# A change to a kernel

A Trainium2 kernel in raw Bass. Each change is traced through the code before it is run; then its result is given, and at the end why.

## The inputs

From the reference program:

~~~python
kernel_name = 'mk_gnn_resnorm_d2_gnn_r32_7c126a'
~~~

The reference program's inputs, by name, type and shape:

~~~text
x: float32 [3125, 128]
src: int32 [53125]
dst: int32 [53125]
edge_type_32: int32 [53125]
edge_weight1: float32 [53125, 1]
L0_gnn_W: float32 [128, 128]
L0_gnn_b: float32 [128]
L0_gnn_gamma: float32 [128]
L0_gnn_beta: float32 [128]
L1_gnn_weight: float32 [8, 128, 128]
L1_gnn_w_comp: float32 [32, 8]
L1_gnn_bias_param: float32 [128]
~~~

## The kernel

This version passes the check below. Parts that the changes do not touch are left out, as marked.

~~~python
from contextlib import ExitStack
import concourse.bass as bass
import numpy as np
from concourse import mybir
F32 = mybir.dt.float32
BF16 = mybir.dt.bfloat16
FP16 = mybir.dt.float16
I32 = mybir.dt.int32
ALU = mybir.AluOpType
ACT = mybir.ActivationFunctionType
AX_X = mybir.AxisListType.X
P = 128
EPS = 1e-5
def gnn_kernel(nc, x, src, dst, etype, eweight, w0, b0, gamma, beta, w1, wcomp, b1, out, xs_dram, x1_dram):
    N, D = x.shape
    E = src.shape[0]
    K = w1.shape[0]
    R = wcomp.shape[0]
    assert D == P
    UNIT = 32
    TILES = -(-E // (UNIT * P)) * UNIT
    HB = -(-N // P)
    NTAIL = N - (HB - 1) * P
    NPAD = HB * P
    WIN = 12
    LAST_BASE = NPAD - WIN
    PASSES = -(-N // WIN) + 1
    KEYS = HB * WIN
    BATCH = 18
    GB = 8
    NB = TILES // (BATCH + GB)
    SPAN = BATCH + GB
    BW = BATCH * WIN
    TG = -(-TILES // P)
    TLAST = TILES - (TG - 1) * P
    FULL_ROWS = E // P - (TG - 1) * P
    REST = E % P
    HALF = 8
    RING = 2 * HALF
    QUAD = 4
    NQ = RING // QUAD
    RINGS = TILES // RING
    PICKS = (HALF - 1, RING - 2)
    STEPS = RINGS + 1
    GROUPS = P // R
    GT = TILES // GROUPS
    CT = 8
    CHUNKS = GT // CT
    CW = CT * GROUPS * K
    TYPE_SLOTS = 3
    EARLY = 7
    X1_PARTS = 3
    QH = -(-HB // 4)
    ADD_STEPS = 13
    assert HB == 4 * (QH - 1) + 1
    assert NQ == 4 and RINGS * RING == TILES and (TILES - RING + PICKS[1] + 1) * P <= E
    assert PICKS[0] // QUAD == 1 and PICKS[1] // QUAD == 3 and len(PICKS) == 2
    assert NB * SPAN == TILES and NB % 2 == 0
    assert GT % CT == 0 and CW <= 512 and TLAST == 32 and 0 < REST
    with ExitStack() as ctx:
        def sb(name, shape, dt):
            return ctx.enter_context(nc.sbuf_tensor(name, shape, dt))
        def ps(name, shape, dt=F32):
            return ctx.enter_context(nc.psum_tensor(name, shape, dt))
        def sem(name):
            return ctx.enter_context(nc.semaphore(name))
# ... lines 67 to 76 left out
        X = sb("X", [P, HB, D], F32)
# ... lines 78 to 106 left out
        OHS = 2 * BATCH
        stage0 = sb("stage0", [P, 2, 2, BATCH], F32)
        sum0 = sb("sum0", [P, NPAD], F32)
        late = sb("late", [P, NPAD + K * RING * WIN], F32)
        sum1 = late[:, 0:NPAD]
        def inside(space, at, dt, *dims):
            words = -(-int(np.prod(dims)) * (4 if dt in (F32, I32) else 2) // 4)
            assert at + words <= space.shape[1]
            names = "abcd"[:len(dims)]
            view = space[:, at:at + words].bitcast(dt).rearrange(
                f"p ({' '.join(names)}) -> p {' '.join(names)}", **dict(zip(names, dims)))
            return view, at + words
        Xparts = sb("Xparts", [P, HB, 3, D], BF16)
        Xp = [Xparts[:, :, i, :] for i in range(3)]
        G0w, at = inside(late, 0, F32, 2 * GB, 3 * D // 2)
        G0, at = inside(late, 0, BF16, 2 * GB, 3, D)
        idx0 = sb("idx0", [P, 2, GB], I32)
        ohw0 = sb("ohw0", [P, 2, GB, WIN], BF16)
        oh_src = sb("oh_src", [P, OHS, P], BF16)
        keys_room = sb("keys_room", [P, OHS * KEYS // 2], F32)
# ... lines 127 to 132 left out
        ITEMS = TG * WIN
        hist_lo = oh_key[:, :, :].rearrange("p s k -> p (s k)")[:, 0:ITEMS * P].rearrange("p (q n) -> p q n", n=P)
        Y_all = sb("Y", [P, HB * D], F32)
        Y = Y_all[:, :].rearrange("p (h f) -> p h f", h=HB)
# ... lines 137 to 140 left out
        is_node, at = inside(sum0, 0, BF16, WIN, TG, P)
        room = sb("room", [P, max((TYPE_SLOTS + 2) * CT * P, BATCH * WIN * HB)], F32)
        types, at = inside(room, 0, I32, TYPE_SLOTS, CT * P)
        oh_type, at = inside(room, at, BF16, 2, CT * P)
        counts, at = inside(room, 0, BF16, 2, HB, BW)
        S, at = inside(room, 0, F32, RING, K, WIN)
# ... lines 147 to 172 left out
        z_ps = [ps(f"z_ps{i}", [P, 512]) for i in range(2)]
        misc = [ps(f"misc{i}", [P, 512]) for i in range(2)]
        coef_ps = [z_ps[0], ring_ps[3]]
        xT_ps = [misc[0], z_ps[1]]
        back_ps = [misc[0], misc[1], z_ps[0], z_ps[1]]
        s_iota = sem("s_iota")
        s_const = sem("s_const")
# ... lines 180 to 188 left out
        s_loop = sem("s_loop")
# ... lines 190 to 206 left out
        s_cnt = sem("s_cnt")
        s_z = sem("s_z")
        s_zadd = sem("s_zadd")
        s_turn = sem("s_turn")
# ... lines 211 to 231 left out
        s_relu = sem("s_relu")
        s_g0 = [sem(f"s_g0_{i}") for i in range(2 * GB)]
        s_stagei = sem("s_stagei")
        s_g0free = sem("s_g0free")
# ... lines 236 to 245 left out
        s_x1d = sem("s_x1d")
        s_ohpick = sem("s_ohpick")
        s_pick = sem("s_pick")
        s_picked = sem("s_picked")
        s_wparts = sem("s_wparts")
        s_merge = sem("s_merge")
        s_bnorm = sem("s_bnorm")
        s_dbcmm = sem("s_dbcmm")
        s_xbeta = sem("s_xbeta")
        s_froot = sem("s_froot")
        s_fshift = sem("s_fshift")
        def passes(eng):
            eng.wait_ge(s_prep, 1)
            return eng.value_load(npass_i[0:1, 0:1], min_val=1, max_val=PASSES)
        halves = (slice(0, (HB + 1) // 2), slice((HB + 1) // 2, HB))
        def four(q):
            hs = slice(4 * q, min(4 * q + 4, HB))
            return hs, slice(hs.start * P, hs.stop * P)
        def block_rows(h):
            return P if h < HB - 1 else NTAIL
        def edges_by_tile(a):
            full = (TG - 1) * P * P
            return (a[0:full].rearrange("(g t p) -> t g p", t=P, p=P),
                    a[full:full + FULL_ROWS * P].rearrange("(t p) -> t p", p=P),
                    a[full + FULL_ROWS * P:E].rearrange("(t p) -> t p", t=1))
        def load_types(eng, c):
            for g in range(GROUPS):
                e0 = (g * GT + c * CT) * P
                n = min(CT * P, E - e0)
                eng.dma_start(types[g * R:(g + 1) * R, c % TYPE_SLOTS, 0:n],
                              etype[e0:e0 + n].partition_broadcast(R)).then_inc(s_types[c % TYPE_SLOTS], 16)
        block = ctx.enter_context(nc.Block())
        @block.sync
        def _(sp):
            def load_edges(tile, a, signal):
                main, rows, rest = edges_by_tile(a)
                sp.dma_start(tile[:, 0:TG - 1, :], main).then_inc(signal, 16)
                sp.dma_start(tile[0:FULL_ROWS, TG - 1, :], rows).then_inc(signal, 16)
                sp.dma_start(tile[FULL_ROWS:FULL_ROWS + 1, TG - 1, 0:REST], rest).then_inc(signal, 16)
            sp.wait_ge(s_pad, 2)
            load_edges(dst_ti, dst, s_ldst)
            load_edges(src_ti, src, s_lsrc)
            load_edges(ew_t, eweight.rearrange("e o -> (e o)"), s_lew)
            for c in range(TYPE_SLOTS, CHUNKS):
                sp.wait_ge(s_oht, c - TYPE_SLOTS + 1)
                load_types(sp, c)
            words = Xparts[:, :, :, :].rearrange("p h i f -> p h (i f)").bitcast(F32)
            sp.wait_ge(s_act, 4)
            sp.wait_ge(s_xs, 5)
            mid = halves[0].stop
            sp.dma_start(xs_dram[0:mid * P, :].rearrange("(h p) f -> p h f", p=P),
                         words[:, 0:mid, :]).then_inc(s_xsst, 16)
            sp.wait_ge(s_xs, 6)
            sp.dma_start(xs_dram[mid * P:(HB - 1) * P, :].rearrange("(h p) f -> p h f", p=P),
                         words[:, mid:HB - 1, :]).then_inc(s_xsst, 16)
            sp.dma_start(xs_dram[(HB - 1) * P:N, :], words[0:NTAIL, HB - 1, :]).then_inc(s_xsst, 16)
            stride = RING * P
            for n, tile in enumerate(PICKS):
                e0 = tile * P
                last = e0 + (RINGS - 1) * stride
                sp.dma_start(picks_i[0:RINGS - 1, n, :], src[e0:last].rearrange("(r x) -> r x", x=stride)[:, 0:P]
                             ).then_inc(s_lpick, 16)
                sp.dma_start(picks_i[RINGS - 1:RINGS, n, :], src[last:last + P].rearrange("(r x) -> r x", r=1)
                             ).then_inc(s_lpick, 16)
                sp.dma_start(picks_i[RINGS:RINGS + 1, n, :], src[e0:e0 + P].rearrange("(r x) -> r x", r=1)
                             ).then_inc(s_lpick, 16)
            for part in range(X1_PARTS):
                h0, h1 = part * (HB - 1) // X1_PARTS, (part + 1) * (HB - 1) // X1_PARTS
                sp.wait_ge(s_x1, h1)
                sp.dma_start(x1_dram[h0 * P:h1 * P, :].rearrange("(h p) f -> p h f", p=P),
                             Xs[:, h0:h1, :]).then_inc(s_x1st, 16)
            sp.wait_ge(s_x1, HB)
            sp.dma_start(x1_dram[(HB - 1) * P:N, :], Xs[0:NTAIL, HB - 1, :]).then_inc(s_x1st, 16)
            for h in range(HB):
                sp.wait_ge(s_outr, h + 1)
                n = block_rows(h)
                sp.dma_start(out[h * P:h * P + n, :], Y[0:n, h, :]).then_inc(s_out, 16)
            sp.wait_ge(s_out, 16 * HB)
        @block.gpsimd
        def _(pool):
            g = nc.gpsimd
            g.memset(wblk[:, :, :], 0.0).then_inc(s_pad, 1)
            g.memset(dst_ti[:, TG - 1, :], -1)
            g.memset(src_ti[:, TG - 1, :], 0)
            g.memset(ew_t[:, TG - 1, :], 0.0).then_inc(s_pad, 1)
            g.memset(types[:, :, :], 0).then_inc(s_pad, 1)
            g.memset(X[:, HB - 1, :], 0.0).then_inc(s_pad, 1)
            g.memset(ones[:, :], 1.0)
            g.memset(zeros[:, :], 0.0)
            g.memset(ident[:, :], 0.0).then_inc(s_iota, 1)
            pool.wait_ge(s_iota, 1)
            g.affine_select(out=ident[:, :], in_=ident[:, :], compare_op=ALU.not_equal, fill=1.0, base=0,
                            pattern=[[-1, P]], channel_multiplier=1)
            g.memset(eps_c[:, :], EPS)
            imprecise = dict(allow_small_or_imprecise_dtypes=True)
            g.iota(iota_row[:, :], [[1, P]], base=0, channel_multiplier=0, **imprecise)
            g.iota(iota_keys[:, :], [[1, KEYS]], base=1, channel_multiplier=0, **imprecise)
            g.iota(node_id[:, :], [[P, HB]], base=0, channel_multiplier=1, **imprecise)
            g.iota(iota_blk[:, :], [[1, HB]], base=0, channel_multiplier=0, **imprecise)
            g.iota(iota_win[:, :], [[1, WIN]], base=0, channel_multiplier=0, **imprecise)
            g.iota(win_ends[:, :], [[WIN, PASSES]], base=WIN, channel_multiplier=0, **imprecise)
            g.iota(part_id[:, :], [[0, 1]], base=0, channel_multiplier=1).then_inc(s_const, 1)
            pool.wait_ge(s_lwc, 16 * GROUPS)
            rest = wblk[:, :, :].rearrange("p g k -> p (g k)")
            for k in range(3):
                g.tensor_copy(wparts[:, k, :], rest).then_inc(s_wparts, 1)
                pool.wait_ge(s_wparts, 2 * k + 1)
                if k < 2:
                    g.tensor_tensor(rest, rest, wparts[:, k, :], ALU.subtract).then_inc(s_wparts, 1)
                    pool.wait_ge(s_wparts, 2 * k + 2)
            pool.wait_ge(s_relid, 1)
            for c in range(CHUNKS):
                pool.wait_ge(s_types[c % TYPE_SLOTS], 16 * GROUPS * (c // TYPE_SLOTS + 1))
                if c >= 2:
                    pool.wait_ge(s_cmm, c - 1)
                g.tensor_scalar(oh_type[:, c % 2, :], types[:, c % TYPE_SLOTS, :], rel_id[:, :], None,
                                ALU.is_equal).then_inc(s_oht, 1)
            n_pass = passes(pool)
            def stage_keys(w, m, b):
                pool.wait_ge(s_oh, (w * NB + m + 1) * BATCH)
                pool.sem_inc(s_turn)
                g.tensor_copy(stage0[:, b, :, :], keylo[:, :, bass.ds(m * SPAN, BATCH)]).then_inc(s_stage0, 1)
            def gather0(w, m, b):
                pool.wait_ge(s_stagei, w * NB + m + 1)
                pool.sem_inc(s_turn)
                for j in range(GB):
                    q = b * GB + j
                    g.indirect_dma_start(G0w[:, q, :], None, xs_dram[:, :],
                                         bass.IndirectOffsetOnAxis(ap=idx0[:, b, j:j + 1], axis=0)
                                         ).then_inc(s_g0[q], 16)
            pool.wait_ge(s_key, 1)
            stage_keys(0, 0, 0)
            stage_keys(0, 1, 1)
            pool.wait_ge(s_xs, 6)
            g.memset(sum0b, 0.0).then_inc(s_zero, 1)
            with pool.Fori(0, n_pass) as w:
                pool.wait_ge(s_xsst, 48)
                pool.sem_inc(s_turn)
                with pool.Fori(0, NB // 2 - 1) as i:
                    for b in range(2):
                        gather0(w, i * 2 + b, b)
                        stage_keys(w, i * 2 + (2 + b), b)
                gather0(w, NB - 2, 0)
                gather0(w, NB - 1, 1)
                pool.wait_ge(s_key, w + 2)
                pool.sem_inc(s_turn)
                stage_keys(w + 1, 0, 0)
                stage_keys(w + 1, 1, 1)
            g.memset(picks[:, :, :, :], 0.0).then_inc(s_picks, 1)
            pool.wait_ge(s_xs, 2)
            pool.wait_ge(s_lw, 16 * 6)
            g.tensor_tensor(X[:, :, :], X[:, :, :], beta_all[:, :].unsqueeze(1).to_broadcast([P, HB, D]),
                            ALU.add).then_inc(s_xbeta, 1)
            pool.wait_ge(s_cev, CHUNKS)
            pool.wait_ge(s_ew, 1)
            g.tensor_tensor(coef[:, :, :], coef[:, :, :], ew[:, :].unsqueeze(2).to_broadcast([P, TILES, K]),
                            ALU.mult).then_inc(s_coef, 1)
            pool.wait_ge(s_x1st, 16 * (X1_PARTS + 1))
            with pool.Fori(0, n_pass) as w:
                with pool.Fori(0, TILES // RING) as i:
                    for b in range(2):
                        pool.wait_ge(s_stage1, w * (TILES // HALF) + i * 2 + b + 1)
                        pool.sem_inc(s_turn)
                        for j in range(HALF):
                            q = b * HALF + j
                            if q in PICKS:
                                continue
                            g.indirect_dma_start(G[:, q, :], None, x1_dram[:, :],
                                                 bass.IndirectOffsetOnAxis(ap=idx[:, b, j:j + 1], axis=0)
                                                 ).then_inc(s_g[q], 16)
        @block.scalar
        def _(act):
            a = nc.scalar
            act.wait_ge(s_pad, 1)
            for g in range(GROUPS):
                act.dma_start(wblk[g * R:(g + 1) * R, g, :], wcomp).then_inc(s_lwc, 16)
            act.wait_ge(s_pad, 3)
            for c in range(TYPE_SLOTS):
                load_types(act, c)
            act.dma_start(X[:, 0:HB - 1, :],
                          x[0:(HB - 1) * P, :].rearrange("(h p) f -> p h f", p=P)).then_inc(s_lx, 16)
            act.dma_start(W0[:, :], w0).then_inc(s_lw, 16)
            act.dma_start(W1[:, :, :], w1.rearrange("k f o -> f k o")).then_inc(s_lw, 16)
            act.dma_start(beta_all[:, :], beta.partition_broadcast(P)).then_inc(s_lw, 16)
            with nc.allow_non_contiguous_dma("three vectors, once"):
                for vec, tile in ((b0, b0_col), (gamma, gamma_col), (b1, b1_col)):
                    act.dma_start(tile[:, :], vec.rearrange("(o u) -> o u", u=1)).then_inc(s_lw, 16)
            act.wait_ge(s_pad, 4)
            act.dma_start(X[0:NTAIL, HB - 1, :], x[(HB - 1) * P:N, :]).then_inc(s_lx, 16)
            def w_out(chunks):
                for c in chunks:
                    act.wait_ge(s_cmm, c + 1)
                    part = slice(c * CT, (c + 1) * CT)
                    a.copy(coef[:, :, :].rearrange("p (g t) k -> p g t k", g=GROUPS)[:, :, part, :],
                           coef_ps[c % 2][:, 0:CW].rearrange("p (t g k) -> p g t k", g=GROUPS, k=K)
                           ).then_inc(s_cev, 1)
            act.wait_ge(s_tr, 3)
            a.copy(relw[:, :], ring_ps[0][:, 0:TILES])
            a.copy(rel[:, :], ring_ps[0][:, 0:TILES]).then_inc(s_edges, 1)
            a.copy(src_i[:, TILES:TILES + RING], ring_ps[1][:, 0:RING]).then_inc(s_edges, 1)
            a.copy(src_i[:, 0:TILES], ring_ps[1][:, 0:TILES]).then_inc(s_edges, 1)
            act.wait_ge(s_tr, 4)
            a.copy(ew[:, :], ring_ps[2][:, 0:TILES]).then_inc(s_ew, 1)
            w_out(range(EARLY))
            n_pass = passes(act)
            act.wait_ge(s_histmm, n_pass * ITEMS + ITEMS)
            a.activation(dinv[:, :], misc[1][:, 0:HB], ACT.Sqrt, bias=ones[:, 0:1]).then_inc(s_deg, 1)
            w_out(range(EARLY, EARLY + 1))
            for part in range(2):
                for half, hs in enumerate(halves):
                    act.wait_ge(s_xs, part * 2 + half + 1)
                    a.copy(Xp[part][:, hs, :], (Xs, Y)[part][:, hs, :]).then_inc(s_act, 1)
                if part == 0:
                    w_out(range(EARLY + 1, CHUNKS - 1))
            for q in range(QH):
                hs, cols = four(q)
                act.wait_ge(s_xT, q + 1)
                a.copy(sum0[:, cols], xT_ps[q % 2][:, 0:cols.stop - cols.start]).then_inc(s_xTc, 1)
            w_out(range(CHUNKS - 1, CHUNKS))
            act.sem_inc(s_cnt, 4)
            def stage_tiles(w, m, b):
                act.wait_ge(s_g0free, w * NB + m + 1)
                at = m * SPAN + BATCH
                a.copy(idx0[:, b, :], src_i[:, bass.ds(at, GB)])
                a.copy(ohw0[:, b, :, :], ohw[:, bass.ds(at, GB), :]).then_inc(s_stagei, 1)
            def counts_out(w, m, b, ahead=False):
                act.wait_ge(s_z, w * NB + m + 1)
                for j in range(BATCH):
                    if ahead and j == GB + 3:
                        stage_tiles(w, m + 1, 1 - b)
                    act.wait_ge(s_cnt_mm, (w * NB + m) * BATCH + (OHS + j + 1))
                    a.copy(counts[:, b, :, j * WIN:(j + 1) * WIN],
                           ring_ps[(b * BATCH + j) % 4][:, 0:KEYS].rearrange("p (h j) -> p h j", j=WIN)
                           ).then_inc(s_cnt, 1)
            with act.Fori(0, n_pass) as w:
                act.wait_ge(s_ohw, w + 1)
                stage_tiles(w, 0, 0)
                stage_tiles(w, 1, 1)
                counts_out(w, 0, 0)
                with act.Fori(0, NB // 2 - 1) as i:
                    counts_out(w, i * 2 + 1, 1, ahead=True)
                    counts_out(w, i * 2 + 2, 0, ahead=True)
                counts_out(w, NB - 1, 1)
            for q in range(QH):
                hs, cols = four(q)
                act.wait_ge(s_dbcmm, q + 1)
                a.copy(Xs_all[:, cols], ring_ps[q % 4][:, 0:cols.stop - cols.start]).then_inc(s_dbc, 1)
            act.wait_ge(s_lw, 16 * 6)
            for q in range(QH):
                hs, cols = four(q)
                act.wait_ge(s_yev, q + 1)
                a.activation(Y_all[:, cols], Y_all[:, cols], ACT.Relu, bias=b0_col[:, :]).then_inc(s_relu, 1)
            act.wait_ge(s_picks, 3)
            a.copy(unit[:, :], ident[:, :])
            a.copy(picks[0:RINGS + 1, :, :, :], picks_hl[:, :, :, :]).then_inc(s_picks, 1)
            act.wait_ge(s_bn, 1)
            a.activation(bn_scale[:, :], bn_mv[:, 1:2], ACT.Sqrt, bias=eps_c[:, :]).then_inc(s_act, 1)
            act.wait_ge(s_bn, 2)
            for q in range(QH):
                hs, cols = four(q)
                a.activation(Y_all[:, cols], Y_all[:, cols], ACT.Identity, bias=bn_shift[:, :],
                             scale=bn_scale[:, :]).then_inc(s_bnorm, 1)
            def normalise(layer, to, made):
                for q in range(QH + 1):
                    if q < QH:
                        hs, cols = four(q)
                        act.wait_ge(s_fev, layer * QH + q + 1)
                        a.activation(rstd[:, hs], mv[:, hs, 1], ACT.Sqrt, bias=eps_c[:, :]).then_inc(s_froot, 1)
                    if q > 0:
                        act.wait_ge(s_fshift, layer * QH + q)
                        for h in range(4 * q - 4, min(4 * q, HB)):
                            a.activation(to[:, h, :], Y[:, h, :], ACT.Identity, bias=shift[:, h:h + 1],
                                         scale=rstd[:, h:h + 1]).then_inc(made, 1)
            normalise(0, Xs, s_x1)
            for b in range(2):
                a.copy(idx[:, b, :], src_i[:, b * HALF:(b + 1) * HALF]).then_inc(s_stage1, 1)
            act.wait_ge(s_x1, HB)
            act.wait_ge(s_xsst, 48)
            for part in range(2):
                for half, hs in enumerate(halves):
                    if part == 1:
                        act.wait_ge(s_x1d, half + 1)
                    a.copy(Xp[part][:, hs, :], (Xs, Y)[part][:, hs, :]).then_inc(s_x1p, 1)
            a.activation(sum1[:, :], Xs_all[:, :], ACT.Identity, bias=b1_col[:, :], scale=0.0).then_inc(s_act, 1)
            def picked_out(w, i, n):
                act.wait_ge(s_pick, (w * RINGS + i) * 2 + (n + 3))
                act.wait_ge(s_mm, w * TILES + i * RING + (PICKS[n] + 1))
                a.copy(G[:, PICKS[n], :], misc[0][:, 0:D]).then_inc(s_picked, 1)
            def sums_out(w, i, ahead=True):
                for q in range(NQ):
                    act.wait_ge(s_mm, w * TILES + i * RING + (RING + (q + 1) * QUAD))
                    if q == 0:
                        act.wait_ge(s_r, w * STEPS + i + 1)
                    a.copy(by_basis[:, :, q * QUAD * WIN:(q + 1) * QUAD * WIN].rearrange("p k (t j) -> p t k j", t=QUAD),
                           ring_ps[q][:, 0:QUAD * K * WIN].rearrange("p (t k j) -> p t k j", t=QUAD, k=K)
                           ).then_inc(s_byb, 1)
                    if q % 2 == 1:
                        t0 = i * RING + (RING + (q // 2) * HALF)
                        a.copy(idx[:, q // 2, :], src_i[:, bass.ds(t0, HALF)]).then_inc(s_stage1, 1)
                        if ahead:
                            picked_out(w, i + 1, q // 2)
            act.sem_inc(s_byb, NQ)
            act.sem_inc(s_picked, 1)
            with act.Fori(0, n_pass) as w:
                picked_out(w, 0, 0)
                picked_out(w, 0, 1)
                with act.Fori(0, RINGS - 1) as i:
                    sums_out(w, i)
                sums_out(w, RINGS - 1, ahead=False)
            normalise(1, Y, s_outr)
        @block.tensor
        def _(pe):
            t = nc.tensor
            pe.wait_ge(s_const, 1)
            pe.wait_ge(s_tab, 1)
            for k, col in ((0, base_t), (1, max_t)):
                for g in range(TG):
                    last = t.matmul(misc[k][0:1, g * P:(g + 1) * P], col[:, g:g + 1], ident[:, :],
                                    start=True, stop=True)
            last.then_inc(s_tr, 1)
            pe.wait_ge(s_lew, 48)
            pe.sem_inc(s_histmm, ITEMS)
            for k, by_tile in enumerate((rel_t, src_t, ew_t)):
                for g in range(TG):
                    n = P if g < TG - 1 else TLAST
                    last = t.transpose(ring_ps[k][:, g * P:g * P + n], by_tile[0:n, g, :], ident[0:n, 0:n])
                last.then_inc(s_tr, 1)
            def w_of_edges(chunks):
                for c in chunks:
                    pe.wait_ge(s_oht, c + 1)
                    if c >= 2:
                        pe.wait_ge(s_cev, c - 1)
                    for j in range(CT):
                        for k in range(3):
                            last = t.matmul(coef_ps[c % 2][:, j * GROUPS * K:(j + 1) * GROUPS * K],
                                            oh_type[:, c % 2, j * P:(j + 1) * P], wparts[:, k, :],
                                            start=(k == 0), stop=(k == 2))
                    last.then_inc(s_cmm, 1)
            pe.wait_ge(s_wparts, 5)
            w_of_edges(range(EARLY))
            n_pass = passes(pe)
            t.matmul(misc[1][:, 0:HB], zeros[:, :], zeros[:, 0:HB], start=True, stop=False,
                     skip_group_check=True)
            with pe.Fori(0, n_pass) as w:
                for q in range(ITEMS):
                    pe.wait_ge(s_hist, w * ITEMS + (q + 1))
                    t.matmul(misc[1][:, 0:HB], hist_lo[:, q, :], hist_blk[:, q, :],
                             start=False, stop=False, skip_group_check=True).then_inc(s_histmm, 1)
            pe.sem_inc(s_cnt_mm, OHS)
            w_of_edges(range(EARLY, CHUNKS - 1))
            pe.wait_ge(s_xs, 2)
            for q in range(-(-HB // 4)):
                if q >= 2:
                    pe.wait_ge(s_xTc, q - 1)
                for j in range(min(4, HB - 4 * q)):
                    last = t.transpose(xT_ps[q % 2][:, j * P:(j + 1) * P], Xs[:, 4 * q + j, :], ident[:, :])
                last.then_inc(s_xT, 1)
            w_of_edges(range(CHUNKS - 1, CHUNKS))
            pe.wait_ge(s_xTc, -(-HB // 4))
            pe.sem_inc(s_z, 2)
            pe.sem_inc(s_g0free, 2)
            pe.sem_inc(s_mm, RING)
            def count(m, b, j):
                if j % 4 == 0:
                    pe.wait_ge(s_oh, m * BATCH + (OHS + min(j + 4, BATCH)))
                if j % 2 == 0:
                    pe.wait_ge(s_cnt, m * BATCH + (j + 2))
                t.matmul(ring_ps[(b * BATCH + j) % 4][:, 0:KEYS], oh_src[:, b * BATCH + j, :],
                         oh_key[:, b * BATCH + j, :], start=True, stop=True).then_inc(s_cnt_mm, 1)
            def aggregate(m, b, j, turn):
                if j == 0:
                    pe.wait_ge(s_cnt, m * BATCH + (4 + BATCH))
                    pe.wait_ge(s_zadd, m * 2 + 2)
                for q in range(j * 3 * HB // BATCH, (j + 1) * 3 * HB // BATCH):
                    last = t.matmul(z_ps[b][:, 0:BW], Xp[q % 3][:, q // 3, :], counts[:, b, q // 3, :],
                                    start=(q == 0), stop=(q == 3 * HB - 1))
                if j == 0:
                    pe.wait_ge(s_stagei, m + 1)
                if j < GB:
                    pe.wait_ge(s_g0[b * GB + j], turn * 16 + 16)
                    for k in range(3):
                        gathered = t.matmul(misc[b][:, j * WIN:(j + 1) * WIN], G0[:, b * GB + j, k, :],
                                            ohw0[:, b, j, :], start=(k == 0), stop=(k == 2))
                if j == GB - 1:
                    gathered.then_inc(s_g0free, 1)
                if j == BATCH - 1:
                    last.then_inc(s_z, 1)
            def step(m, b, turn):
                count(m + 1, 1 - b, 0)
                count(m + 1, 1 - b, 1)
                for j in range(BATCH):
                    aggregate(m, b, j, turn)
                    if j + 2 < BATCH:
                        count(m + 1, 1 - b, j + 2)
            pe.wait_ge(s_cev, CHUNKS)
            pe.wait_ge(s_ew, 1)
            pe.wait_ge(s_act, 4)
            pe.wait_ge(s_xs, 6)
            with pe.Fori(0, n_pass) as w:
                for j in range(BATCH):
                    count(w * NB, 0, j)
                with pe.Fori(0, NB // 2 - 1) as i:
                    step(w * NB + i * 2, 0, w * (NB // 2) + i)
                    step(w * NB + i * 2 + 1, 1, w * (NB // 2) + i)
                turn = w * (NB // 2) + (NB // 2 - 1)
                step(w * NB + NB - 2, 0, turn)
                for j in range(BATCH):
                    aggregate(w * NB + NB - 1, 1, j, turn)
            pe.wait_ge(s_cnt, n_pass * (NB * BATCH) + 4)
            for q in range(QH):
                hs, cols = four(q)
                if q >= 4:
                    pe.wait_ge(s_dbc, q - 3)
                for j in range(hs.stop - hs.start):
                    last = t.matmul(ring_ps[q % 4][:, j * P:(j + 1) * P],
                                    dinv[:, hs.start + j:hs.start + j + 1].to_broadcast([P, P]), ident[:, :],
                                    start=True, stop=True)
                last.then_inc(s_dbcmm, 1)
            pe.wait_ge(s_lw, 16 * 6)
            pe.wait_ge(s_dbc, QH)
            for q in range(QH):
                hs, cols = four(q)
                pe.wait_ge(s_merge, q + 1)
                if q >= 4:
                    pe.wait_ge(s_yev, q - 3)
                t.matmul(ring_ps[q % 4][:, 0:cols.stop - cols.start], W0[:, :], sum0[:, cols],
                         start=True, stop=True).then_inc(s_y, 1)
            def back(layer, by_feature, ready):
                for q in range(QH):
                    hs, cols = four(q)
                    n = layer * QH + q
                    if ready:
                        pe.wait_ge(ready, q + 1)
                    if n >= 4:
                        pe.wait_ge(s_radd, n - 3)
                    for j in range(hs.stop - hs.start):
                        at = cols.start + j * P
                        last = t.transpose(back_ps[n % 4][:, j * P:(j + 1) * P], by_feature[:, at:at + P], ident[:, :])
                    last.then_inc(s_back, 1)
            back(0, Y_all, s_bnorm)
            pe.sem_inc(s_r, 1)
            def sources(i, oh_done):
                pe.wait_ge(s_ohpick, oh_done)
                for part in range(2):
                    last = t.matmul(misc[1][:, 0:2 * P], unit[:, bass.ds(i, 1)].to_broadcast([P, P]),
                                    picks[:, part, :, :].rearrange("p n e -> p (n e)"),
                                    start=(part == 0), stop=(part == 1))
                last.then_inc(s_srcs, 1)
            def pick(w, i, n, part):
                if part == 0:
                    pe.wait_ge(s_ohpick, (w * RINGS + i) * 2 + (n + 3))
                    pe.wait_ge(s_picked, (w * RINGS + i) * 2 + (n + 1))
                half = 3 * HB // 2
                for c in range(half) if part == 0 else range(half, 3 * HB):
                    last = t.matmul(misc[0][:, 0:D], oh_pick[:, n, c // 3, :], Xp[c % 3][:, c // 3, :],
                                    start=(c == 0), stop=(c == 3 * HB - 1))
                if part == 1:
                    last.then_inc(s_pick, 1)
            def tiles_of(w, i, quads, beside=False):
                for q in quads:
                    if q % 2 == 0:
                        pe.wait_ge(s_S, (w * RINGS + i) * 2 + (q // 2 + 1))
                    pe.wait_ge(s_byb, (w * RINGS + i) * NQ + (q + 1))
                    for j in range(q * QUAD, (q + 1) * QUAD):
                        if j in PICKS:
                            pe.wait_ge(s_picked, (w * RINGS + i) * 2 + (PICKS.index(j) + 2))
                        else:
                            pe.wait_ge(s_g[j], (w * RINGS + i) * 16 + 16)
                        at = (j - q * QUAD) * K * WIN
                        t.matmul(ring_ps[q][:, at:at + K * WIN], G[:, j, :],
                                 S[:, j, :, :].rearrange("p k j -> p (k j)"),
                                 start=True, stop=True).then_inc(s_mm, 1)
                    if beside:
                        if q == 2:
                            sources(i + 2, (w * RINGS + i) * 2 + 6)
                        pick(w, i + 1, q // 2, q % 2)
            def through_bases(w, i, step, quads, bank):
                pe.wait_ge(s_byb, (w * RINGS + i) * NQ + (NQ + quads.stop))
                pe.wait_ge(s_add, w * STEPS + step + 1)
                cols = slice(quads.start * QUAD * WIN, quads.stop * QUAD * WIN)
                for k in range(K):
                    last = t.matmul(z_ps[bank][:, cols], W1[:, k, :], by_basis[:, k, cols],
                                    start=(k == 0), stop=(k == K - 1))
                last.then_inc(s_r, 1)
            pe.sem_inc(s_pick, 2)
            pe.wait_ge(s_picks, 4)
            pe.wait_ge(s_radd, QH)
            sources(0, 2)
            pe.wait_ge(s_x1p, 4)
            pe.wait_ge(s_x1d, 4)
            whole, first, second = range(NQ), range(NQ // 2), range(NQ // 2, NQ)
            with pe.Fori(0, n_pass) as w:
                for n in range(2):
                    if n == 1:
                        sources(1, w * RINGS * 2 + 4)
                    for part in range(2):
                        pick(w, 0, n, part)
                with pe.Fori(0, RINGS - 1) as i:
                    tiles_of(w, i, whole, beside=True)
                    through_bases(w, i, i, whole, 0)
                tiles_of(w, RINGS - 1, first)
                through_bases(w, RINGS - 1, RINGS - 1, first, 0)
                tiles_of(w, RINGS - 1, second)
                through_bases(w, RINGS - 1, RINGS - 1, second, 1)
            pe.wait_ge(s_ohpick, n_pass * (RINGS * 2) + 4)
            pe.wait_ge(s_add, n_pass * STEPS + 1)
            back(1, sum1, None)
        @block.vector
        def _(dve):
            v = nc.vector
            class Chain:
                def __init__(self, counter):
                    self.counter, self.n = counter, 0
                def restart(self):
                    dve.sem_inc(s_turn)
                    dve.sem_clear(self.counter)
                    self.n = 0
                def done(self, ins):
                    self.n += 1
                    ins.then_inc(self.counter, 1)
                    dve.wait_ge(self.counter, self.n)
            done = Chain(s_dve).done
            loop = Chain(s_loop)
            dve.wait_ge(s_const, 1)
            done(v.tensor_scalar(part_id[:, :], part_id[:, :], R - 1, None, ALU.bitwise_and))
            v.tensor_copy(rel_id[:, :], part_id[:, :]).then_inc(s_relid, 1)
            dve.wait_ge(s_ldst, 48)
# ... lines 773 to 783 left out
            dve.wait_ge(s_tr, 1)
            v.tensor_copy(base_i[:, :], misc[0][0:1, :])
            v.tensor_copy(base_row0[:, :], misc[0][0:1, :])
            done(v.tensor_copy(base_row[:, :], misc[0][0:1, :]))
            done(v.tensor_tensor(span_row[:, :], misc[1][0:1, :], base_row[:, :], ALU.subtract))
            done(v.tensor_reduce(span_max[:, :], span_row[:, :], AX_X, ALU.max))
            done(v.tensor_scalar(win_ends[:, :], win_ends[:, :], span_max[:, :], None, ALU.is_le))
# ... lines 791 to 827 left out
            def next_windows():
                v.tensor_scalar(relw[:, :], relw[:, :], float(-WIN), None, ALU.add)
                loop.done(v.tensor_scalar(base_row[:, :], base_row[:, :], float(WIN), float(LAST_BASE),
                                          ALU.add, ALU.min))
            def next_starts():
                loop.done(v.tensor_copy(base_i[:, :], base_row[:, :]))
            def pair_starts():
                two = base_row[:, :].rearrange("p (k u) -> p k u", u=2)
                return v.scalar_tensor_tensor(base_two[:, :].unsqueeze(2), two[:, :, 1:2], 4096.0, two[:, :, 0:1],
                                              ALU.mult, ALU.add)
            def two_batches(i, b0=0, n=2):
                first = (i * 2 + b0) * SPAN
                loaded = nc.values_load_multi_w_load_instructions(
                    base_two[0:1, bass.ds(i * SPAN + b0 * SPAN // 2, n * SPAN // 2)],
                    engines=[mybir.EngineType.DVE], min_val=0, max_val=LAST_BASE * 4097,
                    skip_runtime_bounds_check_because="two starts, each clamped to 0..LAST_BASE when made")[1]
                def start(b, tile):
                    at = (b - b0) * SPAN + tile
                    value = loaded[at // 2]
                    value = (value >> 12) if at % 2 else (value & 4095)
                    return value.with_bounds(min_val=0, max_val=LAST_BASE)
                return start
            def starts(tile, n):
                return nc.values_load_multi_w_load_instructions(
                    base_i[0:1, bass.ds(tile, n)], engines=[mybir.EngineType.DVE], min_val=0, max_val=LAST_BASE,
                    skip_runtime_bounds_check_because="clamped to 0..LAST_BASE when made")[1]
            def one_hots(m, b, beside=None):
                dve.wait_ge(s_stage0, m + 1)
                dve.wait_ge(s_cnt_mm, (m + 1) * BATCH)
                for j in range(BATCH):
                    q = b * BATCH + j
                    v.tensor_scalar(oh_src[:, q, :], iota_row[:, :], stage0[:, b, 1, j:j + 1], None, ALU.is_equal)
                    v.tensor_scalar(oh_key[:, q, :], iota_keys[:, :], stage0[:, b, 0, j:j + 1], None,
                                    ALU.is_equal).then_inc(s_oh, 1)
                    if beside and j < ADD_STEPS:
                        for k in range(j * SPAN // ADD_STEPS, (j + 1) * SPAN // ADD_STEPS):
                            beside(k)
            def add_batch(w, i, b, start):
# ... lines 866 to 868 left out
                dve.sem_clear(s_loop2)
                dve.wait_ge(s_z, m + 3)
                chains = [(sum0[:, :], s_loop), (sum0b, s_loop2)]
                per_chain = SPAN // 2
                def add(n):
                    total, counter = chains[n % 2]
                    bank, j = (z_ps, n) if n < BATCH else (misc, n - BATCH)
                    at = start(b, n)
                    ins = v.tensor_tensor(total[:, bass.ds(at, WIN)], total[:, bass.ds(at, WIN)],
                                          bank[b][:, j * WIN:(j + 1) * WIN],
                                          ALU.add).then_inc(counter if n // 2 + 1 < per_chain else s_zadd, 1)
                    if n >= 2:
                        ins._wait_ge(counter, n // 2)
                return add
            def window_one_hots(tiles):
                n = tiles.stop - tiles.start
                some = [P, NB, n, WIN]
                v.tensor_tensor(ohw[:, :, :].rearrange("p (m t) j -> p m t j", m=NB)[:, :, tiles, :],
                                relw[:, :].rearrange("p (m t) -> p m t", m=NB)[:, :, tiles]
                                .unsqueeze(3).to_broadcast(some),
                                iota_win[:, :].unsqueeze(1).unsqueeze(1).to_broadcast(some),
                                ALU.is_equal).then_inc(s_ohw, 1)
            def make_keys():
                loop.restart()
                loop.done(v.tensor_scalar(valid[:, :], relw[:, :], 0.0, None, ALU.is_ge))
                v.scalar_tensor_tensor(keylo[:, 0, :], src_hi[:, :], float(WIN), relw[:, :], ALU.mult, ALU.add)
                loop.done(v.scalar_tensor_tensor(valid[:, :], relw[:, :], float(WIN - 1), valid[:, :], ALU.is_le,
                                                 ALU.mult))
                v.scalar_tensor_tensor(keylo[:, 0, :], keylo[:, 0, :], 1.0, valid[:, :], ALU.add,
                                       ALU.mult).then_inc(s_key, 1)
                window_one_hots(slice(BATCH, SPAN))
            pair_starts()
            dve.wait_ge(s_deg, 1)
# ... lines 902 to 916 left out
            for half, hs in enumerate(halves):
                dve.wait_ge(s_act, 2 + half + 1)
                v.tensor_tensor(Xp[2][:, hs, :], Y[:, hs, :], Xp[1][:, hs, :], ALU.subtract).then_inc(s_xs, 1)
            dve.sem_inc(s_zadd, 4)
            dve.sem_inc(s_oh, OHS)
            with dve.Fori(0, n_pass) as w:
                one_hots(w * NB, 0)
# ... lines 924 to 926 left out
                dve.wait_ge(s_xTc, QH)
                dve.sem_inc(s_turn)
                with dve.Fori(0, (NB - 4) // 2) as i:
                    start = two_batches(i)
# ... lines 931 to 1008 left out
            def one_hot_of_sources(w, i, n):
                dve.wait_ge(s_pick, (w * RINGS + i) * 2 + (n + 1))
                dve.wait_ge(s_srcs, w * RINGS + i + 1)
                v.tensor_tensor(oh_pick[:, n, :, :],
                                misc[1][:, n * P:(n + 1) * P].unsqueeze(1).to_broadcast([P, HB, P]),
                                node_id[:, :].unsqueeze(2).to_broadcast([P, HB, P]),
                                ALU.is_equal).then_inc(s_ohpick, 1)
            dve.wait_ge(s_y, QH)
            dve.sem_inc(s_ohpick, 2)
            for n in range(2):
                one_hot_of_sources(0, 0, n)
            v.tensor_copy(relw[:, :], rel[:, :])
            v.tensor_copy(base_row[:, :], base_row0[:, :])
            done(v.tensor_copy(base_i[:, :], base_row0[:, :]))
            dve.sem_inc(s_add, 1)
            dve.wait_ge(s_x1, HB)
            for half, hs in enumerate(halves):
# ... lines 1026 to 1030 left out
            def coefficients(w, i, b):
                t0 = i * RING + b * HALF
                dve.wait_ge(s_mm, w * TILES + t0 + HALF)
                v.tensor_tensor(
                    S[:, b * HALF:(b + 1) * HALF, :, :],
                    ohw[:, bass.ds(t0, HALF), :].unsqueeze(2).to_broadcast([P, HALF, K, WIN]),
                    coef[:, bass.ds(t0, HALF), :].unsqueeze(3).to_broadcast([P, HALF, K, WIN]),
                    ALU.mult).then_inc(s_S, 1)
# ... lines 1039 to 1053 left out
            with dve.Fori(0, n_pass) as w:
                window_one_hots(slice(0, SPAN))
                dve.wait_ge(s_ohw, n_pass + w + 2)
                dve.sem_inc(s_turn)
                for b in range(2):
                    coefficients(w, 0, b)
# ... lines 1060 to 1082 left out
_INS = ['x', 'src', 'dst', 'edge_type_32', 'edge_weight1', 'L0_gnn_W', 'L0_gnn_b', 'L0_gnn_gamma',
        'L0_gnn_beta', 'L1_gnn_weight', 'L1_gnn_w_comp', 'L1_gnn_bias_param']
_OUTS = [((3125, 128), 'float32')]
def kernel(**inputs):
# ... lines 1087 to 1092 left out
    for name in _INS:
        a = _np.ascontiguousarray(inputs[name])
        arrays[f"in_{name}_dram"] = a
        args.append(nc.dram_tensor(f"in_{name}_dram", a.shape, _mybir.dt.from_np(a.dtype), kind="ExternalInput").ap())
    for i, (shape, dtype) in enumerate(_OUTS):
        dt = _mybir.dt.from_np(_np.dtype(dtype))
        args.append(nc.dram_tensor(f"out_{i}_dram", shape, dt, kind="ExternalOutput").ap())
    args.append(nc.dram_tensor("xs_dram", (3125, 192), _mybir.dt.float32, kind="Internal").ap())
    args.append(nc.dram_tensor("x1_dram", _OUTS[0][0], _mybir.dt.float32, kind="Internal").ap())
# ... lines 1102 to 1106 left out
~~~

## The check

Each version is built for the chip and then run in the instruction-level simulator with its race detector on. The run must end, and the outputs must be finite and agree with the reference within bounds. A version can fail by a data race, a semaphore race, a deadlock, NaN or inf, wrong values, a read of memory that it has not written, or a refusal by the build. The simulator fills memory that was never written with NaN and refuses most reads of bytes that still belong to an earlier tile. The race detector takes semaphore waits and drains, with what follows from them, as order. Queue order serves between TensorE's matmuls and transposes, except in the row-tile case below; on another engine it does not order a compute instruction's write after an earlier compute instruction's read, whatever the distance. It also counts as data races, when nothing orders them, two engines on one PSUM bank and 32-partition quadrant, reads included; two matmuls from different row tiles of one tiling mode into one bank and quadrant; and two Pool instructions in which different Q7 cores both read or both write the same 16 partitions, the cores being counted from each operand's start partition. A wait on an engine's compute instruction covers its earlier compute instructions. Most reads of SBUF or PSUM bytes last written under another tensor's name are refused, padding included.

## Change 1, to the kernel above

~~~diff
--- before.py
+++ after.py
@@ -383,8 +383,8 @@
                 pool.sem_inc(s_turn)
                 with pool.Fori(0, NB // 2 - 1) as i:
                     for b in range(2):
+                        stage_keys(w, i * 2 + (2 + b), b)
                         gather0(w, i * 2 + b, b)
-                        stage_keys(w, i * 2 + (2 + b), b)
                 gather0(w, NB - 2, 0)
                 gather0(w, NB - 1, 1)
                 pool.wait_ge(s_key, w + 2)
@@ -471,12 +471,12 @@
             def counts_out(w, m, b, ahead=False):
                 act.wait_ge(s_z, w * NB + m + 1)
                 for j in range(BATCH):
-                    if ahead and j == GB + 3:
-                        stage_tiles(w, m + 1, 1 - b)
                     act.wait_ge(s_cnt_mm, (w * NB + m) * BATCH + (OHS + j + 1))
                     a.copy(counts[:, b, :, j * WIN:(j + 1) * WIN],
                            ring_ps[(b * BATCH + j) % 4][:, 0:KEYS].rearrange("p (h j) -> p h j", j=WIN)
                            ).then_inc(s_cnt, 1)
+                if ahead:
+                    stage_tiles(w, m + 1, 1 - b)
             with act.Fori(0, n_pass) as w:
                 act.wait_ge(s_ohw, w + 1)
                 stage_tiles(w, 0, 0)
@@ -619,14 +619,15 @@
                 for q in range(j * 3 * HB // BATCH, (j + 1) * 3 * HB // BATCH):
                     last = t.matmul(z_ps[b][:, 0:BW], Xp[q % 3][:, q // 3, :], counts[:, b, q // 3, :],
                                     start=(q == 0), stop=(q == 3 * HB - 1))
-                if j == 0:
+                n = j - (BATCH - 1 - GB)
+                if n == 0:
                     pe.wait_ge(s_stagei, m + 1)
-                if j < GB:
-                    pe.wait_ge(s_g0[b * GB + j], turn * 16 + 16)
+                if 0 <= n < GB:
+                    pe.wait_ge(s_g0[b * GB + n], turn * 16 + 16)
                     for k in range(3):
-                        gathered = t.matmul(misc[b][:, j * WIN:(j + 1) * WIN], G0[:, b * GB + j, k, :],
-                                            ohw0[:, b, j, :], start=(k == 0), stop=(k == 2))
-                if j == GB - 1:
+                        gathered = t.matmul(misc[b][:, n * WIN:(n + 1) * WIN], G0[:, b * GB + n, k, :],
+                                            ohw0[:, b, n, :], start=(k == 0), stop=(k == 2))
+                if n == GB - 1:
                     gathered.then_inc(s_g0free, 1)
                 if j == BATCH - 1:
                     last.then_inc(s_z, 1)
~~~

### Trace

1. The diff, hunk by hunk.
 - Pool: in the inner loop `stage_keys(w, i*2+(2+b), b)` now precedes `gather0(w, i*2+b, b)`. It touches stage0, keylo, idx0, G0, s_oh, s_stage0, s_stagei and s_g0.
 - ACT: `stage_tiles(w, m+1, 1-b)` moves from before copy j = 11 to after copy j = 17. It touches idx0, ohw0, ohw, s_g0free, s_stagei and s_cnt.
 - PE: with n = j - 9, the gathered matmuls move from j = 0..7 to j = 9..16. They touch misc[b], G0, ohw0, s_g0 and s_g0free.

2. Constants. `TILES` is a multiple of 32 and of 26. TG - 1 full groups plus 32 tiles fits 416, which gives NB = 16. `_OUTS` has 3125 rows, so HB = 25. BATCH = 18, GB = 8, OHS = 36. The range n = 0..7 covers all eight G0 slots and all eight 12-column slices of misc. `gathered` is assigned before its use at n == 7, that is j = 16. Coverage is complete.

3. Pool: can stage_keys(m+2) wait for something that needs gather0(m)? It waits for s_oh >= (m+3)*18. The DVE pre-adds 36, so this means the one-hots of batches 0..m.
 - m = 0: the first call needs one_hots(0), printed ahead of the DVE inner loop. It waits for s_stage0 >= 1 and s_cnt_mm >= 18. The former comes from the prologue stage_keys(0,0,0), the latter from PE's `sem_inc(s_cnt_mm, OHS)`. No gather is needed.
 - m = 1: one_hots(1) is needed. PE's step(0) interleaves count(1, j) with aggregate(0, j), so in the passing code one_hots(1) cannot depend on z of batch 0. It cannot need gather0(1).
 - Middle, m = 8: one_hots(8) is needed. The DVE pairs one-hots with `beside` additions. Step 7 counts batch 8 before its own s_z increment, so the additions ahead of one_hots(8) can need z of batch 6 at most. That needs gather0(6), earlier on Pool.
 - Last, m = 13: stage_keys(15) needs one_hots(13), hence at most z(11), hence gather0(11), already issued.
 No cycle arises from the printed lines. The exact DVE tail is left out (931 to 1008).

4. The stage0 overwrite. stage_keys(m+2) writes stage0[b], read by one_hots(m). The s_oh wait counts the last `oh_key` instruction of batch m, and a wait covers the DVE's earlier ones. That closes the WAR. keylo is still protected by one_hots(15), which waits for s_stage0 before the DVE can move on to new keys.

5. ACT: the wait in stage_tiles(m+1) is s_g0free >= m+2. With 2 pre-added, batches 0..m-1 must have their gathered matmuls done.
 - m = 1: batch 0 must be finished, which is step(0), j = 16. Before that, counts_out(1) copies 18 results made by count(1, 0..17), the last issued after aggregate(0, 15). PE then goes to aggregate(0, 16) with only s_g0 waits ahead, and gather0(0) depends on the up-front stage_tiles(0). It completes.
 - m = 8: PE in step(7) reaches j = 16 given gather0(7). That needs stage_tiles(7), at the end of counts_out(6), which needs batch 5's release in step(5). The chain goes backward only.
 - m = 14: stage_tiles(15) needs batch 13's release in step(13). It also completes.

6. Does PE starve at j = 9 of step m? It waits for s_stagei >= m+1, which comes from stage_tiles(m) after counts_out(m-1). aggregate(m, 0) already waits for s_cnt >= 18m+22, which with 4 pre-added means all copies of batch m, and these follow stage_tiles(m) on ACT. So the moved wait is met already. count(m+1, 0..17) in step m needs copies up to index 13 of batch m+1, while ACT may be held in stage_tiles(m+1) between batches m and m+1. That hold asks for batch m-1's release at j = 16 of step m-1, before step m begins. No cycle.
 With the old placement of the matmuls the release came at j = 7; the new one is later but still inside the earlier step.

7. G0 and idx0 reuse. gather0(m) writes G0[b] after s_stagei >= m+1, which follows ACT's wait for gathered(m-2). The reader of G0[b] is finished. ACT rewrites idx0[b] and ohw0[b] after the same release; PE's matmuls had waited for s_g0, so the DMAs that read idx0 had landed. Each s_g0[q] has one transfer in flight per turn, with target turn*16+16. These holds survive.

8. PSUM. misc[b] is written at j = 9..16 and read by the DVE in add(m). The DVE waits for s_z >= m+3. That increment is on the last z matmul at j = 17, after all gathered ones in program order; the Trainium skill, on TensorE, states that matmuls start and complete in program order. The earlier reader, add(m-2), is closed by `s_zadd >= m*2+2` at j = 0. The z_ps[b] group stays open beside groups in misc[b], a different bank, so no start flag clears the other's bits. While PE writes misc[b], the DVE may read misc[1-b], again another bank.

9. Did anything rely on stage_tiles being early? It reads `ohw`, which `make_keys` rewrites through window_one_hots for the next pass. Formerly stage_tiles(15) stood before copy 11 of batch 14. count(14, 16) waits for copies to index 13, so s_z of batch 13 covered that read too. Now the read comes after copy 17 of batch 14 and z(13) no longer covers it. z(14) does, since count(15, 2) onward needs copies up to batch 14's index 17, and count(15, 4) needs copies of batch 15, after stage_tiles(15).
 Whether make_keys runs after only z(13), or after an explicit wait on s_stagei or z(14), is in the lines left out. This stays an open risk. An explicit s_stagei wait there would not deadlock, since step 5 shows that stage_tiles(15) needs only step(13).

10. Pass boundary. ACT waits for s_ohw >= w+1, then stage_tiles of the new batch 0 waits for batch 14's release and that of batch 1 for batch 15's. PE's closing `aggregate(..., 1, j, turn)` loop runs j through 16, so the final release is produced. Pool's gather0(14) and gather0(15) still precede `s_key`, as before. The new stage_keys for the next pass are untouched.

11. Weighing. The printed lines give no cycle, no bank clash and no wrong slot. The riskiest new access is the late read of ohw by stage_tiles(15) against the rewrite for the next pass; only an unseen line can order it, and a data race would be the failure if it does not. For the G0 reuse, `act.wait_ge(s_g0free, w * NB + m + 1)` closes the hazard. The forecast is a pass, with a data race as the main alternative.

Verdict before the run: it passes the check (chance of passing: 69 in 100).

### Result

The version passed the check. It also gave the right result on a Trainium2 chip.

## Why change 1 passed

A near version failed with a data race:

~~~text
PsumBankConflict: PSUM bank conflict (core 0): DVE READ(z_ps0) and the earlier PE WRITE(z_ps0) both use PSUM bank 4, partitions 0-31, and nothing orders them: the earlier instruction is PE instruction #538 and engine DVE is only synchronized with PE instructions through #526.
Prior Instruction I-2183 :  PE Matmult out=[dt.float32@z_ps0_set:[[512, 128], [1, 216]]] in=[dt.bfloat16@room_set+5184:[[10800, 128], [1, 216]], dt.bfloat16@Xparts_set+9472:[[9600, 128], [1, 128]]] start_tensor_calc=False stop_tensor_calc=True tile_size=(128, 128) tile_position=(0, 0) 
[cut]
~~~

From that version to this one:

~~~diff
--- before.py
+++ after.py
@@ -620,8 +620,8 @@
                     last = t.matmul(z_ps[b][:, 0:BW], Xp[q % 3][:, q // 3, :], counts[:, b, q // 3, :],
                                     start=(q == 0), stop=(q == 3 * HB - 1))
-                n = j - (BATCH - GB)
+                n = j - (BATCH - 1 - GB)
                 if n == 0:
                     pe.wait_ge(s_stagei, m + 1)
-                if n >= 0:
+                if 0 <= n < GB:
                     pe.wait_ge(s_g0[b * GB + n], turn * 16 + 16)
                     for k in range(3):
@@ -630,5 +630,6 @@
                 if n == GB - 1:
                     gathered.then_inc(s_g0free, 1)
-                    pe.sem_inc(s_z, 1)
+                if j == BATCH - 1:
+                    last.then_inc(s_z, 1)
             def step(m, b, turn):
                 count(m + 1, 1 - b, 0)
~~~

The change could most easily have broken at the handover of finished sums to DVE. The gathered matmuls now run at j = 9..16, up against the end of the batch, and `dve.wait_ge(s_z, m + 3)` is the printed wait before DVE reads z_ps[b] and misc[b]. `if j == BATCH - 1:` / `last.then_inc(s_z, 1)` keeps it right. At j = 17 `last` is the z matmul q = 74, issued after every gathered one. TensorE matmuls complete in program order (skill page), so its increment covers both banks.

The near version let n run to j = 17 and signalled with `pe.sem_inc(s_z, 1)`, attached to no matmul. The PSUM page says a sequencer increment waits only for dispatch of earlier instructions, not for their completion. The message agrees: the stop matmul on z_ps0 is PE #538, while DVE is synchronised only through #526.

Elsewhere the later staging makes no cycle: `stage_tiles(m + 1)` needs releases of batches 0..m-1 only, all made before step m. Moving `stage_keys` ahead needs one-hots 0..m, which need z(m-2) at most.

The trace in hindsight. The forecast was right. Step 8 decided it: it places s_z on the matmul at j = 17, after all gathered ones, and uses TensorE's completion order. Steps 5 and 6 close the staging cycle; their counts (s_g0free >= m+2 with 2 pre-added, s_cnt >= 18m+22 with 4 pre-added, copies to index 13) recompute as written. Step 3 rested partly on the omitted DVE tail, and step 8 on `add_batch`, part of which is omitted. Step 9 left open whether the next rewrite of `ohw` is ordered after the later `stage_tiles(15)`; the race detector's pass settles that for this run, though the ordering line is not printed.

To carry over. When matmuls move toward the end of a batch whose completion another engine awaits, check that the semaphore increment is attached to the last matmul of the batch, to one issued after it or to a drain, not to a bare `sem_inc` on the PE queue with no covering wait or drain before it.
